# A change to a kernel

A Trainium2 kernel in Tile. Each change is traced through the code before it is run; then its result is given, and at the end why.

## The inputs

From the reference program:

~~~python
kernel_name = 'mk_adj_preln_d4_adj_128_f2ca2a'
~~~

The reference program's inputs, by name, type and shape:

~~~text
x: float32 [64, 256, 128]
adj: float32 [64, 256, 256]
L0_gnn_W: float32 [128, 128]
L0_gnn_b: float32 [128]
L1_gnn_att_w: float32 [256]
L1_gnn_att_b: float32 []
L2_gnn_W1: float32 [256, 128]
L2_gnn_b1: float32 [128]
L2_gnn_g1: float32 [128]
L2_gnn_be1: float32 [128]
L2_gnn_W2: float32 [256, 128]
L2_gnn_b2: float32 [128]
L2_gnn_g2: float32 [128]
L2_gnn_be2: float32 [128]
L3_gnn_ws0: float32 [128, 128]
L3_gnn_bs0: float32 [128]
L3_gnn_wd0: float32 [128, 128]
L3_gnn_bd0: float32 [128]
L3_gnn_wn0: float32 [128, 128]
L3_gnn_bn0: float32 [128]
L3_gnn_wu0: float32 [384, 128]
L3_gnn_bu0: float32 [128]
L3_gnn_ws1: float32 [128, 128]
L3_gnn_bs1: float32 [128]
L3_gnn_wd1: float32 [128, 128]
L3_gnn_bd1: float32 [128]
L3_gnn_wn1: float32 [128, 128]
L3_gnn_bn1: float32 [128]
L3_gnn_wu1: float32 [384, 128]
L3_gnn_bu1: float32 [128]
L3_gnn_ws2: float32 [256, 128]
L3_gnn_bs2: float32 [128]
L3_gnn_wd2: float32 [256, 128]
L3_gnn_bd2: float32 [128]
L3_gnn_wn2: float32 [256, 128]
L3_gnn_bn2: float32 [128]
L3_gnn_wu2: float32 [384, 128]
L3_gnn_bu2: float32 [128]
L3_gnn_ws3: float32 [384, 128]
L3_gnn_bs3: float32 [128]
L3_gnn_wd3: float32 [384, 128]
L3_gnn_bd3: float32 [128]
L3_gnn_wn3: float32 [384, 128]
L3_gnn_bn3: float32 [128]
L3_gnn_wu3: float32 [384, 128]
L3_gnn_bu3: float32 [128]
~~~

## The kernel

This version passes the check below. Parts that the changes do not touch are left out, as marked.

~~~python
from contextlib import ExitStack
import concourse.bass as bass
import concourse.tile as tile
from concourse import mybir
from concourse._compat import with_exitstack
from concourse.masks import make_identity
F32 = mybir.dt.float32
AF = mybir.ActivationFunctionType
ALU = mybir.AluOpType
AX = mybir.AxisListType
BF16 = mybir.dt.bfloat16
FP16 = mybir.dt.float16
P = 128
N = 256
NC = N // P
D = 128
GI = 8
GS = 4
IB, NIB = 32, 8
JB, NJB = 86, 3
NQ = P // IB
ROWS = P - IB
NT = NIB * NJB
NF = NC * NJB
CAP = 128
TB = 4
TE = 6
GAPL, GAPM, GAPE, SETL = 0.4, 0.2, 0.15, 1.0
MSGS = 4
LN_EPS = 1e-5
DEG_EPS = 1e-6
MIN_NORM = 1e-15
U_MAX = 1.0 - 2.0**-23
L2_EPS = 1e-12
SIG_MIN, SIG_MAX = -87.0, 43.0
TINY = 1e-12
def in_turn(main, side):
    got, live = [None, None], [main, side]
    while any(live):
        for n in (0, 0, 1):
            if live[n] is not None:
                try:
                    next(live[n])
                except StopIteration as e:
                    got[n], live[n] = e.value, None
    return got
class Graph:
    pass
class Clock:
    WINDOW, FED = 3.4133, 0.36
    AFTER = {"vector": 0.034, "scalar": 0.034, "gpsimd": 0.07, "tensor": 0.055, "sync": 0.06}
    SETS = {AF.Exp: "natural_log_exp_and_others", AF.Ln: "natural_log_exp_and_others"}
    SETS |= {AF.Gelu: "gelu_and_others", AF.Tanh: "gelu_and_others"}
    def __init__(self, tc):
        self.tc, self.nc = tc, tc.nc
        self.free, self.written, self.read = {}, {}, {}
        self.now = self.end = 0.0
        self.set = self.first = self.kind = self.issue = None
        self.data, self.shares, self.held = 0.0, False, [0.0, 0.0]
        self.window, self.fed, self.full = self.WINDOW, 0.0, True
    def __getattr__(self, name):
        return Engine(self, name, getattr(self.nc, name))
    def since(self, time):
        self.end = self.now = max(self.end, time)
    def cost(self, engine, name, begin, out, args, kw):
        def columns(x):
            n = 1
            for k in x.shape[1:]:
                n *= k
            return n
        n = columns(out)
        if engine == "vector":
            if name in ("tensor_reduce", "bn_stats"):
                n = columns(kw.get("in_", args[1] if len(args) > 1 else None))
            each = {"reciprocal": 0.0055, "tensor_tensor_scan": 0.002}.get(name, 0.00105)
            ends = 0.15 + 0.06 * sum(hasattr(x, "ap") and x.free_size() == 1 for x in args[2:])
            if name == "tensor_tensor" and args[1].dtype == FP16 or self.shares and name.startswith("tensor_scalar"):
                each /= 2
            elif name == "tensor_tensor_reduce":
                ends += 0.04
            ends += n * each
            return ends - 0.082, ends
        if engine == "scalar":
            func = kw.get("func", args[2] if len(args) > 2 else None)
            ends = 0.16 + n * 0.00085 + (0.04 if func else 0)
            ends += sum(0.09 for k in ("bias", "scale") if hasattr(kw.get(k), "shape"))
            if func in self.SETS and self.set != self.SETS[func]:
                self.set = self.SETS[func]
                self.tc.keep_in_program_order(self.nc.scalar.preload_act_table_set(self.set))
                ends += 1.28
            return ends - 0.1 + (0.19 if "accum_out" in kw else 0), ends + (0.2 if "accum_out" in kw else 0)
        if engine == "gpsimd":
            if len(args) > 3 and args[3] == ALU.pow:
                ends = 0.37 + 0.158 * n
            else:
                base, each = {"tensor_tensor": (0.2, 0.0021), "tensor_scalar": (0.23, 0.0031)}.get(name, (0.16, 0.0009))
                ends = base + n * each
            return ends - 0.025, ends
        if engine == "tensor":
            lhsT, rhs = ([kw.get(k, args[p]) if len(args) > p else kw[k] for p, k in ((1, "lhsT"), (2, "rhs"))])
            if name == "transpose":
                lhsT, rhs = rhs, lhsT
            rows, wide = lhsT.shape[0], columns(lhsT)
            n, kind = columns(rhs), (rows <= IB, wide <= IB)
            if name == "transpose":
                busy, ends, fed = 0.12, 0.27, 2
            elif lhsT.dtype == BF16:
                busy, ends, fed = max(0.025, n / 2400 / (4 if rows <= IB else 1)), 0.2, 1
            elif wide <= IB:
                busy, ends, fed = max(0.03, n / 600 / 4), 0.25, 4
            else:
                busy, ends, fed = max(0.22, n / 590), 0.25 + n / 800, 4
            if self.kind != kind and True in (self.kind or ()):
                busy += 0.15
            self.kind = kind
            while begin > self.window:
                self.full = self.fed > self.FED * self.WINDOW * 2400
                self.fed, self.window = 0.0, self.window + self.WINDOW
            self.fed += fed * n * rows * wide / P**2
            return (busy, ends) if self.full else (2 * busy, 1.6 * ends)
        moved = out.shape[0] * n * 1.6e-5
        return max(0.4, moved), 1.7 + moved
    def could(self, time, engine, functions, shares):
        other = functions and functions != self.set
        if shares:
            time = max(time, self.held[engine == "vector"])
        return max(time, self.free.get(engine, 0.0)) + (SETL if other else 0.0)
    fill = None
    def keep_warm(self, begin):
        lhsT, rhs, out = self.fill
        gap = begin - self.free.get("tensor", 0.0)
        n = int((gap - GAPM) / GAPE) if gap > GAPL and begin > 100 else 0
        if any(end > self.free.get("tensor", 0.0) for end, _ in self.read.get(out.name, {}).values()):
            n = 0
        for _ in range(n):
            self.tc.keep_in_program_order(
                self.nc.tensor.matmul(out, lhsT=lhsT, rhs=rhs, start=False, stop=False, skip_group_check=True)
            )
            self.fed += rhs.shape[1]
    @staticmethod
    def box(x):
        (step, n), *free = x.ap
        p, f = divmod(x.offset, step) if step else (0, x.offset)
        return x.name, (p, p + n, f, f + 1 + sum(abs(k) * (m - 1) for k, m in free))
    @staticmethod
    def shared(engine, name, ins):
        wide = [x for x in ins if x.ap[1:] and (len(x.ap) > 2 or x.ap[1][1] > 1)]
        if engine == "gpsimd":
            return bool(wide) and name in ("tensor_tensor", "tensor_copy") and max(x.free_size() for x in wide) >= P
        if engine != "vector" or any(x.name.startswith(("bank", "pagg")) for x in ins):
            return False
        if name.startswith("tensor_scalar") or name == "tensor_copy":
            return True
        two = ("tensor_tensor", "scalar_tensor_tensor", "tensor_tensor_reduce")
        return name in two and len({x.dtype for x in ins}) == 1
    @staticmethod
    def meet(a, b):
        return a[0] < b[1] and b[0] < a[1] and a[2] < b[3] and b[2] < a[3]
    def took(self, engine, name, args, kw):
        tiles = [(k, x) for k, x in (*enumerate(args), *kw.items()) if hasattr(x, "shape") and hasattr(x, "name")]
        out = kw.get("out", args[0] if args else None)
        ins = [self.box(x) for k, x in tiles if k not in (0, "out", "accum_out")]
        outs = [self.box(x) for k, x in tiles if k in (0, "out", "accum_out")]
        begin = self.now
        after = self.AFTER[engine]
        for at, of in ((self.written, ins), (self.written, outs), (self.read, outs)):
            for name_, box in of:
                for other, (end, by) in at.get(name_, {}).items():
                    if (by != engine or of is ins and engine != "tensor") and self.meet(box, other):
                        begin = max(begin, end + after)
        self.data = max(self.data, begin)
        begin = max(begin, self.free.get(engine, 0.0))
        self.shares = self.shared(engine, name, [x for k, x in tiles if k not in (0, "out", "accum_out")])
        if self.shares:
            begin = max(begin, self.held[engine == "vector"])
        self.issue = begin
        if engine == "tensor" and self.fill:
            self.keep_warm(begin)
        busy, ends = self.cost(engine, name, begin, out, args, kw)
        self.free[engine] = begin + busy
        if self.shares:
            self.held[engine == "gpsimd"] = begin + ends
        for at, of in ((self.read, ins), (self.written, outs)):
            for name_, box in of:
                at.setdefault(name_, {})[box] = begin + ends, engine
        return begin + ends
class Engine:
    def __init__(self, clock, name, engine):
        self.clock, self.name, self.engine = clock, name, engine
    def __getattr__(self, op):
        f = getattr(self.engine, op)
        def issue(*args, **kw):
            c = self.clock
            func = kw.get("func", args[2] if self.name == "scalar" and len(args) > 2 else None)
            fresh, c.fresh = not c.first, (self.name, c.SETS.get(func))
            c.end = max(c.end, c.took(self.name, op, args, kw))
            if fresh:
                c.first = *c.fresh, c.shares
            return c.tc.keep_in_program_order(f(*args, **kw))
        return issue
class Sparse:
    def __init__(self, ctx, tc, w, most):
        self.tc, self.nc, self.w, self.most = tc, tc.nc, w, most
        self.const = ctx.enter_context(tc.tile_pool(name="const", bufs=1))
        self.nc = self.clock = Clock(tc)
        self.sb = ctx.enter_context(tc.tile_pool(name="sb", bufs=2))
        psum = bass.MemoryType.PSUM
        self.free = {"ps": 7, "psa": 1}
        for name, bufs in self.free.items():
            setattr(self, name, ctx.enter_context(tc.tile_pool(name=name, bufs=bufs, space=psum)))
        self.free |= {"msg": MSGS, "pre": 3}
        self.closed = {name: [0.0] * n for name, n in self.free.items()}
    def t(self, name, shape, bufs=None, dtype=F32):
        return self.sb.tile(shape, dtype, tag=name, name=name, bufs=bufs)
    def bank(self, pool, shape=(P, NC, N)):
        yield from self.take(pool.name)
        return pool.tile(list(shape), F32, tag="bank", name="bank")
    def take(self, name):
        while not self.closed[name]:
            yield
        time = self.closed[name].pop(0)
        if time > self.clock.end:
            self.clock.since(time)
            yield
    def close(self, pool):
        self.give(pool.name)
    def give(self, name):
        self.closed[name].append(self.clock.end)
    def c(self, name, shape, dtype=F32):
        return self.const.tile(shape, dtype, tag=name, name=name)
    def column(self, name, src, out=None):
        if out is None:
            out = self.c(name, [P, 1])
        self.nc.sync.dma_start(out=out, in_=src.rearrange("(p o) -> p o", o=1))
        return out
    def row(self, name, src, out=None):
        if out is None:
            out = self.c(name, [P, src.shape[0]])
        self.nc.sync.dma_start(out=out, in_=src.rearrange("(o f) -> o f", o=1).broadcast_to([P, src.shape[0]]))
        return out
    def matrix(self, name, src, pool=None):
        k = src.shape[0] // P
        out = (pool or self.const).tile([P, k, src.shape[1]], F32, tag=name, name=name)
        self.nc.sync.dma_start(out=out, in_=src.rearrange("(k p) n -> p k n", p=P))
        return out
    def full(self, name, shape, value):
        out = self.c(name, shape)
        self.nc.vector.memset(out, value)
        return out
    def mm(self, out, pairs):
        for n, (lhsT, rhs) in enumerate(pairs):
            self.nc.tensor.matmul(out, lhsT=lhsT, rhs=rhs, start=n == 0, stop=n == len(pairs) - 1)
    def pow(self, out, base, exponent):
        self.nc.gpsimd.tensor_tensor(out, base, exponent, ALU.pow)
    def rsqrt(self, out, base, least, op=ALU.add):
        self.nc.gpsimd.tensor_scalar(out, base, least, None, op)
        self.pow(out, out, self.mhalf[:, : out.shape[1]])
    def dot(self, out, a, b):
        junk = self.t("junk", [P, D], bufs=1)
        self.nc.vector.tensor_tensor_reduce(
            out=junk, in0=a, in1=b, scale=1.0, scalar=0.0, op0=ALU.mult, op1=ALU.add, accum_out=out
        )
    @staticmethod
    def over(row, n):
        return row.rearrange("p (o d) -> p o d", o=1).to_broadcast([P, n, row.shape[1]])
    @staticmethod
    def along(col, n):
        return col.rearrange("p (k o) -> p k o", o=1).to_broadcast([P, col.shape[1], n])
    @staticmethod
    def width(j):
        return min(JB, N - j * JB)
    def ready(self, n, part):
        return self.left[part] >= n and all(self.left[other] > n - k for other, k in self.behind[part])
    def at(self, n, part):
        times = [self.when.get((other, n - k), 0.0) for other, k in [(part, 1)] + self.behind[part]]
        return max(times)
    def leave(self, n, part):
        self.left[part] = n + 1
        self.when[part, n] = self.clock.end
    def together(self, n, pieces):
        ends = []
        def piece(one):
            yield from one
            ends.append(self.clock.end)
        self.live += [[self.clock.end, n, "", piece(one), None, self.clock.end] for one in pieces]
        while len(ends) < len(pieces):
            yield
        self.clock.since(max(ends))
    def enter(self, n, old, new):
        while not self.ready(n, new):
            yield
        self.leave(n, old)
        self.clock.since(self.at(n, new))
        yield
    def setup(self):
        nc, w = self.nc, self.w
        self.ident = self.c("ident", [P, P])
        make_identity(self.tc.nc, self.ident)
        self.ones = self.full("ones", [P, P], 1.0)
        self.half = self.full("half", [P, 2 * NC], 0.5)
        self.mhalf = self.full("mhalf", [P, NT], -0.5)
        self.setup_lanes()
        self.w0 = self.matrix("w0", w["L0_gnn_W"])
        self.b0 = self.row("b0", w["L0_gnn_b"])
        self.attw = self.c("attw", [P, 2])
        self.column(None, w["L1_gnn_att_w"][D : 2 * D], self.attw[:, 0:1])
        self.column(None, w["L1_gnn_att_w"][0:D], self.attw[:, 1:2])
        self.attb = self.row("attb", w["L1_gnn_att_b"])
        self.w1 = self.matrix("w1", w["L2_gnn_W1"])
        wsum = self.c("wsum", [P, 2])
        nc.vector.tensor_reduce(wsum, self.w1, AX.X, ALU.add)
        nc.vector.tensor_scalar_mul(wsum, wsum, 1.0 / D)
        for k in range(2):
            nc.vector.tensor_scalar(self.w1[:, k, :], self.w1[:, k, :], wsum[:, k : k + 1], None, ALU.subtract)
        self.b1 = self.row("b1", w["L2_gnn_b1"])
        bsum = self.c("bsum", [P, 1])
        nc.vector.tensor_reduce(bsum, self.b1, AX.X, ALU.add)
        nc.vector.tensor_scalar_mul(bsum, bsum, -1.0 / D)
        nc.vector.tensor_scalar(self.b1, self.b1, bsum[:, 0:1], None, ALU.add)
        self.g1 = self.row("g1", w["L2_gnn_g1"])
        nc.vector.tensor_scalar_mul(self.g1, self.g1, float(D) ** 0.5)
        self.be1 = self.row("be1", w["L2_gnn_be1"])
        self.products()
        self.w2 = self.matrix("w2", w["L2_gnn_W2"])
        self.b2 = self.row("b2", w["L2_gnn_b2"])
        self.g2 = self.row("g2", w["L2_gnn_g2"])
        self.be2 = self.row("be2", w["L2_gnn_be2"])
        self.pagg = self.psa.tile([P, 2, NC, D], F32, tag="pagg", name="pagg")
        nc.vector.memset(self.pagg, 0.0)
        self.clock.fill = self.identb, self.off[:, 0], self.pagg[:, 1].rearrange("p c d -> p (c d)")
    def products(self):
        nc = self.nc
        w1, b1, g1 = self.w1, self.b1, self.g1
        turned = self.table[:, 2, 6:, :]
        pt = self.ps.tile([P, 2, D], F32, tag="bank", name="bank")
        for k in range(2):
            nc.tensor.transpose(pt[:, k, :], w1[:, k, :], self.ident)
        nc.vector.tensor_copy(turned, pt)
        col = self.c("b1col", [P, 1])
        pb = self.ps.tile([P, 4], F32, tag="bank", name="bank")
# ... lines 341 to 351 left out
        pq = self.ps.tile([P, D], F32, tag="bank", name="bank")
# ... lines 353 to 360 left out
        nc.vector.tensor_tensor(self.w1g, w1, self.over(g1, 2), ALU.mult)
    def fold(self):
        nc, w = self.nc, self.w
        self.wsd, self.bsd, self.wn, self.bu = [], [], [], []
        room = self.table.rearrange("p j i d -> p (j i d)")
        turn = 0
        def matrix(at, src):
            k = src.shape[0] // P
            out = room[:, at : at + src.shape[0]].rearrange("p (k n) -> p k n", k=k)
            nc.sync.dma_start(out=out, in_=src.rearrange("(k p) n -> p k n", p=P))
            return out
# ... lines 372 to 549 left out
        for a, of in enumerate((adj, g.adjT)):
# ... lines 551 to 570 left out
        for k, of in enumerate((g.adjT, g.adj)):
            nc.gpsimd.tensor_tensor(of, of, self.over(binv[:, k, :], NC), ALU.mult)
            yield
    def lanes(self, n, g):
# ... lines 575 to 589 left out
        at = self.t("at", [P, 2, NF])
# ... lines 591 to 610 left out
        held = self.t("held", [P, NF, CAP], bufs=1, dtype=FP16)
# ... lines 612 to 626 left out
        def block_row(i):
            c, q = divmod(i, NQ)
            rows = slice(q * IB, (q + 1) * IB)
            pr = yield from self.bank(self.ps, (P, NJB, CAP))
            for j in range(NJB):
                f = c * NJB + j
                self.mm(pr[:, j, :], [(pos[rows, f, :], own[rows, f, :])])
            yield
            nc.vector.tensor_tensor(g.hot[:, i * NJB : (i + 1) * NJB, :], pr, self.lane1, ALU.is_equal)
            yield
            self.close(self.ps)
            yield
        def targets(q):
            rows = slice(q * IB, (q + 1) * IB)
            pr = yield from self.bank(self.ps, (P, NC, NJB, IB))
            for c in range(NC):
                for j in range(NJB):
                    f = c * NJB + j
                    self.mm(pr[:, c, j, :], [(own[rows, f, :], pos[rows, f, P - IB :])])
            yield
            nc.scalar.copy(g.tgt.rearrange("p (c q j) t -> p c q j t", c=NC, q=NQ)[:, :, q, :, :IB], pr)
            yield
            self.close(self.ps)
            yield
        yield from self.together(n, [block_row(i) for i in range(NIB)] + [targets(q) for q in range(NQ)])
# ... lines 652 to 718 left out
    def layer1(self, n, g):
# ... lines 720 to 750 left out
        rows = self.t("rows", [P, 2, N])
# ... lines 752 to 761 left out
        def gate():
            for c in range(NC):
                nc.vector.tensor_scalar(z[:, c, :], ni, neg[:, c, 0:1], SIG_MAX, ALU.add, ALU.min)
                yield
            nc.scalar.activation(z, z, AF.Exp)
            yield
            nc.scalar.activation(z, z, AF.Ln, bias=1.0)
            yield
# ... lines 770 to 904 left out
        yield
    def messages(self, pre, m, rs):
        nc = self.nc
        nc.vector.tensor_tensor(m, pre, self.along(rs, D), ALU.mult)
        yield
        self.close(self.ps)
        self.give("pre")
        yield
        nc.scalar.activation(m, m, AF.Gelu)
        yield
    def squares(self, out, of):
        junk = self.t("junka", [P, N], bufs=1)[:, :D]
        self.nc.scalar.activation(junk[: of.shape[0]], of, AF.Square, accum_out=out)
    def layer2(self, n, g):
# ... lines 919 to 927 left out
        def turned():
            pt = yield from self.bank(self.ps, (P, N))
            self.mm(pt, [(self.q, hT)])
            yield
            nc.scalar.activation(t2, pt, AF.Identity, bias=self.qb)
            yield
            self.close(self.ps)
            yield
        def near_squares():
            pa = yield from self.bank(self.ps, (P, NJB, D))
            for j in range(NJB):
                w = self.width(j)
                self.mm(pa[:w, j, :], [(hT[:, j * JB : j * JB + w], self.w1[:, 0, :])])
            yield
            for j in range(NJB):
                w = self.width(j)
                self.squares(a2[:w, j : j + 1], pa[:w, j, :])
                yield
            self.close(self.ps)
            yield
        def far_squares():
            pc = yield from self.bank(self.ps, (P, NC, D + 1))
            for c in range(NC):
                self.mm(pc[:, c, :], [(hT[:, c * P : (c + 1) * P], self.w1c)])
            yield
            for c in range(NC):
                self.squares(c2[:, c : c + 1], pc[:, c, :D])
                yield
            nc.vector.scalar_tensor_tensor(c2, pc[:, :, D], self.b1sq, c2, ALU.add, ALU.add)
            yield
            self.close(self.ps)
            yield
        def diagonal():
            po = yield from self.bank(self.ps, (P, NC, D))
            for c in range(NC):
                self.mm(po[:, c, :], [(hT[:, c * P : (c + 1) * P], self.w1own)])
            yield
            nc.vector.tensor_tensor(own, po, self.over(self.b1, NC), ALU.add)
            yield
            self.close(self.ps)
            yield
            for c in range(NC):
                self.squares(var[:, NT + c : NT + c + 1], own[:, c, :])
                yield
        def sources():
            pa = yield from self.bank(self.ps, (P, NJB, D))
            for j in range(NJB):
                w = self.width(j)
                self.mm(pa[:w, j, :], [(hT[:, j * JB : j * JB + w], self.w1g[:, 0, :])])
            yield
            a = self.near
            w = self.width(NJB - 1)
            b1 = self.over(self.b1g, NJB)
            nc.vector.tensor_tensor(a[:JB, : NJB - 1], pa[:JB, : NJB - 1], b1[:JB, : NJB - 1], ALU.add)
            yield
            nc.vector.tensor_tensor(a[:w, NJB - 1], pa[:w, NJB - 1], self.b1g[:w], ALU.add)
            yield
            self.close(self.ps)
            for j in range(NJB):
                while self.gathered[j] < NC * n or not self.folded:
                    yield
                near = a[:, j].rearrange("p (o d) -> p o d", o=1).to_broadcast([ROWS, NIB, D])
                nc.sync.dma_start(out=table[:ROWS, j], in_=near)
                yield
        def targets():
            pc = yield from self.bank(self.ps, (P, NC, D))
            for c in range(NC):
                self.mm(pc[:, c, :], [(hT[:, c * P : (c + 1) * P], self.w1g[:, 1, :])])
            yield
            far = self.t("far", [P, NC * D], bufs=1)
            nc.scalar.copy(far, pc.rearrange("p c d -> p (c d)"))
            yield
            self.close(self.ps)
            while min(self.gathered) < NC * n or not self.folded:
                yield
            for q in range(NQ):
                of = self.over(far, NJB)[q * IB : (q + 1) * IB]
                rows = table[ROWS:, :, q * NC : (q + 1) * NC].rearrange("p j c d -> p j (c d)")
                nc.sync.dma_start(out=rows, in_=of)
                yield
        yield from self.together(n, [turned(), near_squares(), far_squares()])
        yield from self.enter(n, "layer2", "pairs")
        def adjacent(js):
            pt = yield from self.bank(self.ps)
            for k, j in enumerate(js):
                w = self.width(j)
                for c in range(NC):
                    nc.tensor.transpose(pt[:w, k, c * P : (c + 1) * P], g.adj[:, c, j * JB : j * JB + w], self.ident)
            yield
            for k, j in enumerate(js):
# ... lines 1018 to 1039 left out
        def far():
            for q in range(NQ):
                of = c2[q * IB : (q + 1) * IB].rearrange("p (o c) -> p o c", o=1).to_broadcast([IB, NJB, NC])
                nc.scalar.copy(entries[P - IB :, :, q::NQ, 2 * IB], of)
                yield
        yield from self.together(n, [f(js) for f in (adjacent, sums) for js in ((0, 1), (2,))] + [far()])
        g.wgt = self.t("wgt", [P, NT, IB], bufs=2)
        def entries_of(t0):
            pq = yield from self.bank(self.ps, (P, TE, 2 * IB + 1))
            for t in range(t0, t0 + TE):
                i, j = divmod(t, NJB)
                self.mm(pq[:, t - t0, :], [(g.hot[:, t, :], entries[:, j, i, :])])
            yield
            tgt = g.tgt[:, t0 : t0 + TE, :]
            nc.vector.tensor_tensor(g.wgt[:, t0 : t0 + TE, :], pq[:, :, :IB], tgt[:, :, :IB], ALU.mult)
            yield
            own2 = self.t("own2", [P, TE, IB + 1])
            nc.vector.tensor_tensor(own2, pq[:, :, IB:], tgt, ALU.mult)
            yield
            self.close(self.ps)
            nc.vector.tensor_reduce(var[:, t0 : t0 + TE], own2, AX.X, ALU.add)
            yield
        yield from self.together(n, [entries_of(t0) for t0 in range(0, NT, TE)] + [sources(), targets(), diagonal()])
        rs = self.t("rs2", [P, NT + NC])
        nc.vector.tensor_scalar(rs, var, 0.0, D * LN_EPS, ALU.max, ALU.add)
        yield
        nc.scalar.activation(rs, rs, AF.Ln)
        yield
        std = self.t("std", [P, NT])
        nc.scalar.activation(std, rs[:, :NT], AF.Exp, scale=0.5)
        yield
        nc.scalar.activation(rs, rs, AF.Exp, scale=-0.5)
        yield
        pt = yield from self.bank(self.ps, (P, P))
        nc.tensor.transpose(pt[:NT], std, self.ident)
        yield
        stdT = self.t("stdT", [NT, P])
        nc.scalar.copy(stdT, pt[:NT])
        yield
        self.close(self.ps)
        nc.sync.dma_start(out=g.hot[JB : JB + 1], in_=stdT)
        yield
        yield from self.enter(n, "pairs", "messages")
        g.sums = 0
        pagg = self.pagg[:, 0]
        def own_messages():
            for c in range(NC):
                nc.vector.scalar_tensor_tensor(
                    own[:, c, :], own[:, c, :], rs[:, NT + c : NT + c + 1], self.g1, ALU.mult, ALU.mult
                )
                yield
            nc.vector.tensor_tensor(own, own, self.over(self.be1, NC), ALU.add)
            yield
            nc.scalar.activation(own, own, AF.Gelu)
            yield
        def block_sums(c, j):
            ts = [(c * NQ + q) * NJB + j for q in range(NQ)]
            yield from self.take("pre")
            pre = yield from self.bank(self.ps, (P, TB, CAP))
            for q, t in enumerate(ts):
                self.mm(pre[:, q, :], [(g.hot[:, t, :], table[:, j, q * NC + c, :])])
            self.gathered[j] += 1
            yield
            yield from self.take("msg")
            m = self.t("msg", [P, TB, D], bufs=MSGS)
            yield from self.messages(pre, m, rs[:, ts[0] : ts[-1] + 1 : NJB])
            g.sums += 1
            for q, t in enumerate(ts):
                nc.tensor.matmul(
                    pagg[q * IB : (q + 1) * IB, c, :],
                    lhsT=g.wgt[:, t, :],
                    rhs=m[:, q, :],
                    start=g.sums == 1,
                    stop=g.sums == NC * NJB,
                    skip_group_check=True,
                )
            self.give("msg")
            yield
        yield from self.together(n, [block_sums(c, j) for j in range(NJB) for c in range(NC)] + [own_messages()])
        while not self.ready(n, "update"):
            yield
        agg = self.t("agg", [P, NC, D], bufs=1)
# ... lines 1122 to 1128 left out
        for c in range(NC):
            nc.tensor.transpose(pt[:, c * P : (c + 1) * P], agg[:, c, :], self.ident)
        yield
        aggT = self.t("aggT", [P, N], bufs=1)
# ... lines 1133 to 1154 left out
    def layer3(self, n, g):
# ... lines 1156 to 1159 left out
        for k in range(4):
            if k == 2:
                yield from self.enter(n, "layer3", "end")
            ins = {0: [0], 1: [1], 2: [2, 1], 3: [3, 1, 0]}[k]
            psd = yield from self.bank(self.ps)
# ... lines 1165 to 1173 left out
            if k < 3:
# ... lines 1175 to 1179 left out
                yield
                f.append(self.t(f"f{k + 1}", [P, N], bufs=2 if k < 2 else 1))
                nc.scalar.activation(f[-1], po, AF.Tanh, bias=self.bu[k])
                yield
                self.close(self.ps)
                yield
            else:
                po = yield from self.bank(self.ps, (P, NC, D))
                for c in range(NC):
# ... lines 1189 to 1202 left out
        yield
        nc.sync.dma_start(out=g.out.rearrange("(c p) d -> p c d", p=P), in_=xo)
        yield
    def load(self, n, g, x, adj, out):
        nc = self.nc
        g.x, g.adj, g.out = self.t("x", [P, NC, D]), self.t("adj", [P, NC, N], bufs=7), out[n]
        nc.sync.dma_start(out=g.adj, in_=adj[n].rearrange("(c p) n -> p c n", p=P))
        nc.sync.dma_start(out=g.x, in_=x[n].rearrange("(c p) d -> p c d", p=P))
        yield
    def run(self, x, adj, out, B):
        def point(one):
            at = []
            while hasattr(one, "gi_frame") and one.gi_frame:
                at.append((one.gi_code.co_name, one.gi_frame.f_lineno))
                one = one.gi_yieldfrom
            return tuple(at)
        first = {}
        layers = {
            "load": (lambda n, g: self.load(n, g, x, adj, out), "load"),
            "adjacency": (self.adjacency, "adjacency"),
            "scaled": (self.scaled, "scaled"),
            "layer0": (self.layer0, "layer0"),
            "lanes": (self.lanes, "hot"),
            "layer1": (self.layer1, "map"),
            "layer2": (self.layer2, "update"),
            "layer3": (self.layer3, "end"),
        }
        self.behind = {
            "load": [("end", 7), ("layer0", 2)],
            "adjacency": [("load", 0), ("layer0", 2), ("end", 6)],
            "scaled": [("pairs", 0)],
            "layer0": [("adjacency", 0), ("map", 3)],
            "lanes": [("load", 0), ("places", 2)],
            "places": [("hot", 2)],
            "hot": [("messages", 3), ("pairs", 3)],
# ... lines 1238 to 1242 left out
            "messages": [],
            "update": [("end", 2)],
            "layer3": [("update", 0), ("scaled", 0)],
            "end": [],
        }
        graphs = [Graph() for _ in range(B)]
        clock = self.clock
        loaded = self.load(0, graphs[0], x, adj, out)
        next(loaded)
        self.setup()
        self.left = dict.fromkeys(self.behind, 0)
        self.when = {}
        begun = dict.fromkeys(layers, 0)
        lead = {}
        live = self.live = [[clock.end, -1, "", self.fold(), None, clock.end]]
        live.append([clock.end, 0, "load", loaded, "load", clock.end])
        begun["load"] = 1
        while self.left["end"] < B:
            for name, (layer, last) in layers.items():
                n = begun[name]
                if n < B and self.ready(n, name):
                    live.append([self.at(n, name), n, name, layer(n, graphs[n]), last, self.at(n, name)])
                    begun[name] += 1
            points = [point(one[3]) for one in live]
            begin = [clock.could(one[0] + lead.get(p, 0.0), *first.get(p, (None, None, False))) for one, p in zip(live, points)]
            soon = min(begin) + 0.05
            k = min((k for k in range(len(live)) if begin[k] <= soon), key=lambda k: (live[k][1], begin[k]))
            one = live[k]
            clock.now, clock.end = min(one[0], one[5]), one[0]
            clock.data = 0.0
            clock.first = clock.issue = None
            over = next(one[3], live) is live
            if clock.first:
                first[points[k]] = clock.first
                lead[points[k]] = clock.data - one[0]
                one[5] = clock.issue
            else:
                one[5] = clock.end
            one[0] = max(clock.end, one[0] + 0.02)
            if over:
                clock.end = one[0]
                live.remove(one)
                if one[4]:
                    self.leave(one[1], one[4])
class Dense:
    def __init__(self, ctx, tc, w):
        self.tc, self.nc, self.w = tc, tc.nc, w
        self.const = ctx.enter_context(tc.tile_pool(name="const", bufs=1))
        self.sb = ctx.enter_context(tc.tile_pool(name="sb", bufs=2))
        self.pair = ctx.enter_context(tc.tile_pool(name="pair", bufs=1))
        self.big = ctx.enter_context(tc.tile_pool(name="big", bufs=2))
        self.ps = ctx.enter_context(tc.tile_pool(name="ps", bufs=4, space=bass.MemoryType.PSUM))
        self.psr = ctx.enter_context(tc.tile_pool(name="psr", bufs=2, space=bass.MemoryType.PSUM))
        self.setup()
    def t(self, name, shape, pool=None, bufs=None):
        return (pool or self.sb).tile(shape, F32, tag=name, name=name, bufs=bufs)
    def kept(self, name, shape):
        return self.t(name, shape, bufs=1)
    def bank(self):
        return self.ps.tile([P, NC, N], F32, tag="bank", name="bank")
    def c(self, name, shape):
        return self.const.tile(shape, F32, tag=name, name=name)
    def column(self, name, src):
        out = self.c(name, [P, 1])
        self.nc.sync.dma_start(out=out, in_=src.rearrange("(p o) -> p o", o=1))
        return out
    def row(self, name, src, out=None):
        if out is None:
            out = self.c(name, [P, src.shape[0]])
        self.nc.sync.dma_start(out=out, in_=src.rearrange("(o f) -> o f", o=1).broadcast_to([P, src.shape[0]]))
        return out
    def matrix(self, name, src):
        k = src.shape[0] // P
        out = self.c(name, [P, k, src.shape[1]])
        self.nc.sync.dma_start(out=out, in_=src.rearrange("(k p) n -> p k n", p=P))
        return out
    def full(self, name, shape, value):
        out = self.c(name, shape)
        self.nc.vector.memset(out, value)
        return out
    def setup(self):
# ... lines 1324 to 1329 left out
        self.w0 = self.matrix("w0", w["L0_gnn_W"])
        self.b0 = self.row("b0", w["L0_gnn_b"])
        self.attw = self.c("attw", [P, 2])
        nc.sync.dma_start(out=self.attw[:, 0:1], in_=w["L1_gnn_att_w"][0:D].rearrange("(p o) -> p o", o=1))
        nc.sync.dma_start(out=self.attw[:, 1:2], in_=w["L1_gnn_att_w"][D : 2 * D].rearrange("(p o) -> p o", o=1))
        self.attb = self.row("attb", w["L1_gnn_att_b"])
        self.w1 = self.matrix("w1", w["L2_gnn_W1"])
        wsum = self.c("wsum", [P, 2])
# ... lines 1338 to 1342 left out
        pb = self.bank()
        nc.tensor.matmul(pb[:, 0, 0:1], lhsT=self.ones[:, :P], rhs=self.b1, start=True, stop=True)
        nc.vector.scalar_tensor_tensor(self.b1, pb[:, 0, 0:1], -1.0 / D, self.b1, ALU.mult, ALU.add)
        self.g1 = self.column("g1", w["L2_gnn_g1"])
# ... lines 1347 to 1369 left out
    def mm(self, out, pairs):
        for n, (lhsT, rhs) in enumerate(pairs):
            self.nc.tensor.matmul(out, lhsT=lhsT, rhs=rhs, start=n == 0, stop=n == len(pairs) - 1)
    def pow(self, out, base, exponent):
        self.nc.gpsimd.tensor_tensor(out, base, exponent, ALU.pow)
    def rsqrt(self, out, x, tmp):
        nc = self.nc
        nc.scalar.activation(out, x, AF.Sqrt)
        yield
        nc.vector.reciprocal(out, out)
        yield
        nc.gpsimd.tensor_tensor(tmp, x, out, ALU.mult)
        yield
        nc.vector.scalar_tensor_tensor(tmp, tmp, -0.5, out, ALU.mult, ALU.mult)
        nc.vector.scalar_tensor_tensor(out, tmp, 1.5, out, ALU.add, ALU.mult)
    def normalize(self, out, x, relu=False):
        nc = self.nc
        part = self.t("lnpart", [P, NC, 8])
# ... lines 1388 to 1402 left out
        for c in range(NC):
            if relu:
                nc.vector.tensor_scalar(out[:, c, :D], out[:, c, :D], rs[:, c : c + 1], 0.0, ALU.mult, ALU.max)
            else:
                nc.vector.tensor_scalar_mul(out[:, c, :D], out[:, c, :D], rs[:, c : c + 1])
    def pre_norm(self, x, ones=False):
        nc = self.nc
        h = self.t("h1" if ones else "h", [P, NC, D + ones])
        if ones:
            nc.vector.memset(h[:, :, D:], 1.0)
        yield from self.normalize(h, x, relu=True)
# ... lines 1414 to 1421 left out
    def spread(self, out, cols):
        for c, col in enumerate(cols):
            self.mm(out[:, c * P : (c + 1) * P], [(col.to_broadcast([P, P]), self.ident)])
# ... lines 1425 to 1456 left out
    def layer1(self, x, adjT):
        nc = self.nc
        F = NC * N
# ... lines 1460 to 1599 left out
    def dot(self, out, a, b, junk):
        self.nc.vector.tensor_tensor_reduce(
            out=junk, in0=a, in1=b, scale=1.0, scalar=0.0, op0=ALU.mult, op1=ALU.add, accum_out=out
        )
# ... lines 1604 to 1637 left out
    def layer2_messages(self, adj_rows, front):
# ... lines 1639 to 1642 left out
        def summed(i0, z, ab):
            for g in range(GI):
                self.dot(agg[:, i0 + g : i0 + g + 1], z[:, g, :], ab[:, g, :], junk)
                if g % 2:
                    yield
        before = None
        for i0 in range(0, N, GI):
# ... lines 1650 to 1652 left out
            for g0 in range(0, GI, GS):
                pr = self.psr.tile([P, GS, N], F32, tag="pr", name="pr")
# ... lines 1655 to 1666 left out
    def layer2_tail(self, front, agg):
# ... lines 1668 to 1685 left out
        return xo
    def inverse_norms(self, rows, name):
        nc = self.nc
        s = self.t("l2s", [P, NC])
# ... lines 1690 to 1704 left out
    def layer3(self, x, adj, adjT, rinv, cinv):
# ... lines 1706 to 1745 left out
        return xo
    def load(self, b, x, adj, x_dram, adj_dram):
        self.nc.sync.dma_start(out=x, in_=x_dram[b].rearrange("(c p) d -> p c d", p=P))
        self.nc.sync.dma_start(out=adj, in_=adj_dram[b].rearrange("(c p) n -> p c n", p=P))
# ... lines 1750 to 1765 left out
    def messages(self, b, adj_dram, front):
        def adj_rows(i0):
            return adj_dram[b, i0 : i0 + GI, :].rearrange("(o g) n -> o g n", o=1).broadcast_to([P, GI, N])
        return self.layer2_messages(adj_rows, front[0])
    def tail(self, b, out, front, agg):
        x = yield from self.layer2_tail(front[0], agg)
        x = yield from self.layer3(x, *front[1])
        self.nc.sync.dma_start(out=out[b].rearrange("(c p) d -> p c d", p=P), in_=x)
@with_exitstack
def net_kernel(ctx: ExitStack, tc: tile.TileContext, ins, out: bass.AP):
    x, adj = ins["x"], ins["adj"]
    B = x.shape[0]
    nc = tc.nc
    kept = ctx.enter_context(tc.tile_pool(name="kept", bufs=1))
    most = kept.tile([P, NF], F32, tag="most", name="most")
# ... lines 1781 to 1783 left out
    one = kept.tile([P, 2], F32, tag="one", name="one")
    nc.vector.tensor_reduce(one[:, 0:1], most, AX.X, ALU.max)
    nc.gpsimd.partition_all_reduce(one[:, 1:2], one[:, 0:1], P, bass.bass_isa.ReduceOp.max)
    over = kept.tile([P, 1], mybir.dt.int32, tag="over", name="over")
# ... lines 1788 to 1798 left out
_INS = ["x", "adj", "L0_gnn_W", "L0_gnn_b", "L1_gnn_att_w", "L1_gnn_att_b"]
_INS += [f"L2_gnn_{n}" for n in ("W1", "b1", "g1", "be1", "W2", "b2", "g2", "be2")]
_INS += [f"L3_gnn_{n}{i}" for i in range(4) for n in ("ws", "bs", "wd", "bd", "wn", "bn", "wu", "bu")]
def kernel(**inputs):
# ... lines 1803 to 1806 left out
    arrays, args = {}, {}
    for name in _INS:
        a = _np.atleast_1d(_np.ascontiguousarray(inputs[name]))
        arrays[f"in_{name}_dram"] = a
        args[name] = nc.dram_tensor(f"in_{name}_dram", a.shape, mybir.dt.from_np(a.dtype), kind="ExternalInput").ap()
    out = nc.dram_tensor("out_0_dram", inputs["x"].shape, F32, kind="ExternalOutput").ap()
# ... lines 1813 to 1817 left out
~~~

## The check

Each version is built for the chip and then run in the instruction-level simulator with its race detector on. The run must end, and the outputs must be finite and agree with the reference within bounds. A version can fail by a data race, a semaphore race, a deadlock, NaN or inf, wrong values, a read of memory that it has not written, or a refusal by the build. The simulator fills memory that was never written with NaN and refuses most reads of bytes that still belong to an earlier tile. Tile gives a tile its slot at its first write; tiles of one tag take their slots in the order in which the code first writes them, while other ready work may be reordered; a deadlock over slots is found when the kernel is built.

## Change 1, to the kernel above

~~~diff
--- before.py
+++ after.py
@@ -25,6 +25,7 @@
 CAP = 128
 TB = 4
 TE = 6
+PERIOD = 53.0
 GAPL, GAPM, GAPE, SETL = 0.4, 0.2, 0.15, 1.0
 MSGS = 4
 LN_EPS = 1e-5
@@ -57,6 +58,7 @@
         self.now = self.end = 0.0
         self.set = self.first = self.kind = self.issue = None
         self.data, self.shares, self.held = 0.0, False, [0.0, 0.0]
+        self.row = None
         self.window, self.fed, self.full = self.WINDOW, 0.0, True
     def __getattr__(self, name):
         return Engine(self, name, getattr(self.nc, name))
@@ -88,12 +90,14 @@
                 self.set = self.SETS[func]
                 self.tc.keep_in_program_order(self.nc.scalar.preload_act_table_set(self.set))
                 ends += 1.28
-            return ends - 0.1 + (0.19 if "accum_out" in kw else 0), ends + (0.2 if "accum_out" in kw else 0)
+            if "accum_out" in kw:
+                return ends - 0.01, ends + 0.2
+            return max(ends - 0.1, 0.21), ends
         if engine == "gpsimd":
             if len(args) > 3 and args[3] == ALU.pow:
                 ends = 0.37 + 0.158 * n
             else:
-                base, each = {"tensor_tensor": (0.2, 0.0021), "tensor_scalar": (0.23, 0.0031)}.get(name, (0.16, 0.0009))
+                base, each = {"tensor_tensor": (0.27, 0.0021), "tensor_scalar": (0.31, 0.0031)}.get(name, (0.16, 0.0009))
                 ends = base + n * each
             return ends - 0.025, ends
         if engine == "tensor":
@@ -101,27 +105,40 @@
             if name == "transpose":
                 lhsT, rhs = rhs, lhsT
             rows, wide = lhsT.shape[0], columns(lhsT)
-            n, kind = columns(rhs), (rows <= IB, wide <= IB)
+            n = columns(rhs)
             if name == "transpose":
-                busy, ends, fed = 0.12, 0.27, 2
+                busy, ends, fed = 0.11, 0.27, 2
             elif lhsT.dtype == BF16:
-                busy, ends, fed = max(0.025, n / 2400 / (4 if rows <= IB else 1)), 0.2, 1
+                busy, ends, fed = max(0.025, n / 2400), 0.2, 1
+                if rows <= IB:
+                    row, self.row = self.row, self.box(lhsT)[1][0]
+                    busy = 0.055 if self.row == row and n > IB else 0.025 if self.row == row else 0.012
             elif wide <= IB:
                 busy, ends, fed = max(0.03, n / 600 / 4), 0.25, 4
             else:
                 busy, ends, fed = max(0.22, n / 590), 0.25 + n / 800, 4
-            if self.kind != kind and True in (self.kind or ()):
-                busy += 0.15
-            self.kind = kind
             while begin > self.window:
                 self.full = self.fed > self.FED * self.WINDOW * 2400
                 self.fed, self.window = 0.0, self.window + self.WINDOW
             self.fed += fed * n * rows * wide / P**2
             return (busy, ends) if self.full else (2 * busy, 1.6 * ends)
-        moved = out.shape[0] * n * 1.6e-5
-        return max(0.4, moved), 1.7 + moved
-    def could(self, time, engine, functions, shares):
+        within = args[1] if len(args) > 1 else kw["in_"]
+        moved = max(out.shape[0] * n * 1.6e-5, 0.4 if "dram" in within.name else 0.62)
+        return moved, 1.6 + moved
+    @staticmethod
+    def tiling(name, args, kw):
+        lhsT, rhs = [kw.get(k, args[p]) if len(args) > p else kw[k] for p, k in ((1, "lhsT"), (2, "rhs"))]
+        if name == "transpose":
+            return False, False
+        return lhsT.shape[0] <= IB, lhsT.free_size() <= IB
+    def turn(self, kind):
+        if kind is None or self.kind is None or kind == self.kind:
+            return 0.0
+        return (0.095 if True in kind else 0.0) + (0.14 if True in self.kind else 0.0)
+    def could(self, time, engine, functions, shares, kind=None):
         other = functions and functions != self.set
+        if engine == "tensor":
+            return max(time, self.free.get(engine, 0.0) + self.turn(kind))
         if shares:
             time = max(time, self.held[engine == "vector"])
         return max(time, self.free.get(engine, 0.0)) + (SETL if other else 0.0)
@@ -173,6 +190,9 @@
         self.shares = self.shared(engine, name, [x for k, x in tiles if k not in (0, "out", "accum_out")])
         if self.shares:
             begin = max(begin, self.held[engine == "vector"])
+        if engine == "tensor":
+            begin = max(begin, self.free.get(engine, 0.0) + self.turn(self.tiling(name, args, kw)))
+            self.kind = self.tiling(name, args, kw)
         self.issue = begin
         if engine == "tensor" and self.fill:
             self.keep_warm(begin)
@@ -193,9 +213,11 @@
             c = self.clock
             func = kw.get("func", args[2] if self.name == "scalar" and len(args) > 2 else None)
             fresh, c.fresh = not c.first, (self.name, c.SETS.get(func))
-            c.end = max(c.end, c.took(self.name, op, args, kw))
+            end = c.took(self.name, op, args, kw)
+            if self.name != "sync":
+                c.end = max(c.end, end)
             if fresh:
-                c.first = *c.fresh, c.shares
+                c.first = *c.fresh, c.shares, c.kind if self.name == "tensor" else None
             return c.tc.keep_in_program_order(f(*args, **kw))
         return issue
 class Sparse:
@@ -278,14 +300,18 @@
         self.left[part] = n + 1
         self.when[part, n] = self.clock.end
     def together(self, n, pieces):
+        yield from self.begun(n, pieces)
+    def begun(self, n, pieces):
         ends = []
         def piece(one):
             yield from one
             ends.append(self.clock.end)
-        self.live += [[self.clock.end, n, "", piece(one), None, self.clock.end] for one in pieces]
-        while len(ends) < len(pieces):
-            yield
-        self.clock.since(max(ends))
+        self.live += [[self.clock.end, n, "", piece(one), None, self.clock.end, None, None] for one in pieces]
+        def joined():
+            while len(ends) < len(pieces):
+                yield
+            self.clock.since(max(ends))
+        return joined()
     def enter(self, n, old, new):
         while not self.ready(n, new):
             yield
@@ -1059,7 +1085,8 @@
             self.close(self.ps)
             nc.vector.tensor_reduce(var[:, t0 : t0 + TE], own2, AX.X, ALU.add)
             yield
-        yield from self.together(n, [entries_of(t0) for t0 in range(0, NT, TE)] + [sources(), targets(), diagonal()])
+        filled = self.begun(n, [sources(), targets()])
+        yield from self.together(n, [entries_of(t0) for t0 in range(0, NT, TE)] + [diagonal()])
         rs = self.t("rs2", [P, NT + NC])
         nc.vector.tensor_scalar(rs, var, 0.0, D * LN_EPS, ALU.max, ALU.add)
         yield
@@ -1079,6 +1106,7 @@
         self.close(self.ps)
         nc.sync.dma_start(out=g.hot[JB : JB + 1], in_=stdT)
         yield
+        yield from filled
         yield from self.enter(n, "pairs", "messages")
         g.sums = 0
         pagg = self.pagg[:, 0]
@@ -1216,6 +1244,8 @@
                 at.append((one.gi_code.co_name, one.gi_frame.f_lineno))
                 one = one.gi_yieldfrom
             return tuple(at)
+        def due(one):
+            return one[1] * PERIOD - tail.get(one[6], 0.0)
         first = {}
         layers = {
             "load": (lambda n, g: self.load(n, g, x, adj, out), "load"),
@@ -1254,27 +1284,33 @@
         self.when = {}
         begun = dict.fromkeys(layers, 0)
         lead = {}
-        live = self.live = [[clock.end, -1, "", self.fold(), None, clock.end]]
-        live.append([clock.end, 0, "load", loaded, "load", clock.end])
+        tail, begun_at = {}, {}
+        live = self.live = [[clock.end, -1, "", self.fold(), None, clock.end, None, None]]
+        live.append([clock.end, 0, "load", loaded, "load", clock.end, None, None])
         begun["load"] = 1
         while self.left["end"] < B:
             for name, (layer, last) in layers.items():
                 n = begun[name]
                 if n < B and self.ready(n, name):
-                    live.append([self.at(n, name), n, name, layer(n, graphs[n]), last, self.at(n, name)])
+                    live.append([self.at(n, name), n, name, layer(n, graphs[n]), last, self.at(n, name), None, None])
                     begun[name] += 1
-            points = [point(one[3]) for one in live]
-            begin = [clock.could(one[0] + lead.get(p, 0.0), *first.get(p, (None, None, False))) for one, p in zip(live, points)]
+            for one in live:
+                if one[6] is None:
+                    one[6] = point(one[3])
+                    one[7] = lead.get(one[6], 0.0), first.get(one[6], (None, None, False))
+            begin = [clock.could(one[0] + one[7][0], *one[7][1]) for one in live]
             soon = min(begin) + 0.05
-            k = min((k for k in range(len(live)) if begin[k] <= soon), key=lambda k: (live[k][1], begin[k]))
+            k = min((k for k in range(len(live)) if begin[k] <= soon), key=lambda k: (due(live[k]), begin[k]))
             one = live[k]
+            p, one[6] = one[6], None
+            begun_at.setdefault(one[1], []).append((p, one[0]))
             clock.now, clock.end = min(one[0], one[5]), one[0]
             clock.data = 0.0
             clock.first = clock.issue = None
             over = next(one[3], live) is live
             if clock.first:
-                first[points[k]] = clock.first
-                lead[points[k]] = clock.data - one[0]
+                first[p] = clock.first
+                lead[p] = clock.data - one[0]
                 one[5] = clock.issue
             else:
                 one[5] = clock.end
@@ -1284,6 +1320,9 @@
                 live.remove(one)
                 if one[4]:
                     self.leave(one[1], one[4])
+                    if one[4] == "end":
+                        for p, time in begun_at.pop(one[1]):
+                            tail[p] = clock.end - time
 class Dense:
     def __init__(self, ctx, tc, w):
         self.tc, self.nc, self.w = tc, tc.nc, w
~~~

### Trace

1. The diff, hunk by hunk.
 - `PERIOD = 53.0`: a constant of the Python scheduler. `self.row = None`: a field of the timing model.
 - `cost`: new figures for ScalarE, GpSimd, TensorE and DMA. It reads `self.box(lhsT)` and `within.name`.
 - `tiling`, `turn`, `could`, `took`: the switch of PE tile shape becomes a delay before issue.
 - `issue`: a DMA no longer advances `c.end`; `c.first` gets a fourth item.
 - `together` is split into `begun`, which starts the pieces, and a join generator.
 - `layer2`: `sources()` and `targets()` are started apart and joined by `yield from filled`. This touches `table`, `self.near`, tag `far`, PSUM tag `bank`, `g.hot`, `rs2`, `std`, `stdT`.
 - `run`: entries of `live` grow to eight items, points are cached, and priority becomes `(due(live[k]), begin[k])`. This can reorder emission for every tag.

2. Does any model code raise while the kernel is built? `tiling("matmul", args, kw)` with `mm`'s call has `len(args)` 1, so it takes `kw["lhsT"]` and `kw["rhs"]`. A transpose has three positional arguments, so `args[1]` and `args[2]` exist. `within = args[1] if len(args) > 1 else kw["in_"]` meets only `dma_start(out=..., in_=...)` calls in the printed lines. The DRAM names are `in_..._dram`, and `box` already returns `x.name` for access patterns. `turn(None)` returns 0.0 before testing `True in kind`. `turn`, `tiling` and `row` are real attributes, so `Clock.__getattr__` does not catch them.

3. Are the lists consistent? `begun` appends `[end, n, "", piece, None, end, None, None]`, and the two initial entries and the layer entries also have eight items. `could(one[0] + one[7][0], *one[7][1])` receives three defaults or four recorded items, and `kind=None` covers the shorter case. `due` closes over `tail`, assigned before the while loop calls it. The local dict `begun` and the method `self.begun` are separate names. Closed.

4. Is `begun` itself a generator, so that nothing would start until joined? Its `yield`s are all inside the nested `piece` and `joined`, so it is a plain function. `self.live += ...` runs at once, and `filled` is only the join. `together` does `yield from self.begun(n, pieces)`, which keeps its old meaning.

5. Can block sums read `table` before it is filled? `sources` issues three DMAs and `targets` four, each after the `gathered` wait. `yield from filled` stands before `enter(n, "pairs", "messages")` and before the `block_sums` pieces exist. Every read of `table[:, j, q * NC + c, :]` is therefore emitted after the writes, and Tile orders the data. Closed by `yield from filled`.

6. Can the fill overwrite the previous graph's table? For n = 0 the threshold is 0, and `self.folded` is needed. For n = 1, `gathered[j]` must be 2; for n = 5, 10. It is incremented after the matmuls that read column j are emitted, so the DMA is recorded as a later write. The threshold lines are unchanged.

7. Does `rs` still need anything from the two moved pieces? `rs` reads `var`. Its writers are `entries_of` (0 to 23) and `diagonal` (`NT + c`), both still in the `together` before it. `sources` writes `self.near` and `table`; `targets` writes `far` and `table`. Neither writes `var`.

8. The `rs2`, `std`, `stdT` writes may now come before the previous graph has gathered. Is there a slot for `rs2`, with two buffers? Graph n enters `pairs` only when `left["pairs"] >= n`, so graph n-1 has passed `enter(n-1, "pairs", "messages")`. That call needs `left["messages"] >= n-1`, hence n-2 has left messages. At n = 2, the slot wanted is graph 0's, whose messages are over. `g.wgt` follows the same bound.

9. `far` has one buffer. Could graph n+1 write it before graph n's four DMAs are emitted? Graph n leaves `pairs` only after `filled`, and n+1's `targets` begin after its own entry into `pairs`. The same gate covers `self.near`. Closed.

10. The stdT DMA may now precede the table DMAs on the sync queue. It writes `g.hot[JB : JB + 1]` after all `entries_of` matmuls of the graph are emitted, since the `together` joined them. The table DMAs wait for matmuls of graph n-1, emitted earlier by the `gathered` loop. No cycle forms. No new partition start or dtype appears: both ends of each DMA are unchanged.

11. Can the bank waits lock? `sources` and `targets` close their bank before waiting on `gathered`, so the transpose of `std` can take one. Block sums hold a `pre` token and a bank while awaiting `msg`, which is returned by blocks already past `messages`. A spinning piece has its time raised by 0.02, so it falls outside `soon` in the end and does not starve others.

12. The new priority is the harder question. `due` is `n * PERIOD - tail`, and `tail[p]` is larger for an earlier code point, so among one graph's pieces an earlier stage now outranks a later one. Before, equal `n` and equal `begin` gave the first list entry.

13. Test on `own2`, two slots, four `entries_of` pieces. Each piece writes `wgt`, writes `own2`, then reduces. If three `own2` writes were emitted before the first reduce, the third would need a slot released by a later VectorE instruction, and program order would close a cycle. No token guards this tag.

14. Do the model times produce that? `g.hot` takes the F32 `stdT` by a sync DMA; no cast is possible there, so the matmuls run at F32 cost: 6 × 0.22 = 1.32 µs per piece on TensorE. VectorE needs about 0.35 + 0.36 + 0.36 = 1.07 µs per piece, so piece A normally reaches its reduce before piece B's matmuls end. Three waiting pieces need about 2.6 µs or more of VectorE held by more urgent work, such as graph n-1's messages at roughly 0.6 µs per block. Those blocks are themselves paced by 4 × 0.22 = 0.88 µs of TensorE. With an empty `tail` (until the first graph ends) the old tie order holds. The deadlock is possible but not shown by these numbers.

15. The other one-buffer tags have explicit gates: `agg` and `aggT` by `ready(n, "update")`, `f3` by `enter(n, "layer3", "end")`; `msg` and `pre` have tokens. The hidden bodies of adjacent, sums, layer1 and part of `behind` cannot be tested for the same inversion.

16. Does dropping DMA times from `c.end` remove a real wait? `c.end` feeds only the timing model and the Python scheduler's times, those of `closed` among them. The dependencies come from Tile's tracking, which by design generates all semaphores. No data order is lost, so races and wrong values have no source.

17. Weighing: the restructured join is sound. The remaining risk is a slot deadlock at build through the stage-first priority, with `own2` the most exposed, and it depends on a pile-up that the TensorE pacing tends to prevent. The riskiest new access, the early start of the table fill, is closed by `yield from filled`. A pass is the likelier forecast, with deadlock as the alternative.

Verdict before the run: it passes the check (chance of passing: 64 in 100).

### Result

The version deadlocked.

~~~text
DeadlockException: Deadlock detected!
Tile own2_3494 (needed by I-3495, InstTensorTensor from kernel.py::221) is waiting for a slot of tag 'own2' (without tag= or offset=, a tile's tag is its name) of pool 'sb' (bufs=2); all of that tag's slots are held by own2_3383, own2_3486.
If the tiles on a line above must be live at the same time, raise bufs= for their tag or give some of them another tag.
  line 1852, in kernel: with tile.TileContext(nc) as tc:
~~~

## Trying a fix

Step 13 found this: own2_3494, needed by I-3495, is a third product while own2_3383 and own2_3486 hold both slots (bufs=2), their reduces not yet emitted. The new due() ordering permits it. Each product and its reduce can be emitted together; that needs neither space nor tokens.

~~~diff
--- before.py
+++ after.py
@@ -1082,5 +1082,4 @@
             own2 = self.t("own2", [P, TE, IB + 1])
             nc.vector.tensor_tensor(own2, pq[:, :, IB:], tgt, ALU.mult)
-            yield
             self.close(self.ps)
             nc.vector.tensor_reduce(var[:, t0 : t0 + TE], own2, AX.X, ALU.add)
~~~

Without the yield, no other piece can emit between an own2 product and its reduce, so a later product waits only for VectorE work already ahead of it. Slots, SBUF bytes and arithmetic stay the same, and the bank is returned after its last read. The schedule shifts slightly. The remaining risk is the same inversion on a tag in left-out lines, such as those of adjacent, sums or layer1, which this deadlock could have hidden. Chance of passing: 77 in 100.

The patched version passed the check.

The pass confirms that emitting the reduce straight after the product removes this deadlock, for the check; the patched version was not run on a chip. It cures the fault under any priority and gives up the chance to emit another piece's work between the two. "waits only for VectorE work already ahead of it" holds for the slot alone; the product also waits for its matmuls into `pq`. The risk named in left-out lines was a guess.

## Why change 1 failed

A slot is freed only after its tile's last use, and `keep_in_program_order` fixes each engine's order as the generators emit it. So if a tile's last use comes after a `yield`, another piece's first write of that tag can be emitted ahead of it. When every slot is held and the use that would free one is queued behind that write, or depends on work that is, neither can run. The earlier key `(live[k][1], begin[k])` ranked one graph's candidates by start time, ties going to the older piece in the list. That habit favoured draining; it was no guarantee.

On a chip. The build stops while the instructions are being ordered, so no program exists and nothing reaches a chip.

The trace in hindsight. Steps 12 and 13 reached the mechanism: an earlier stage outranks a later one, and "No token guards this tag." Step 14 then dismissed it: "The deadlock is possible but not shown by these numbers."

Its arithmetic recounts correctly, but the only competing VectorE work it timed was graph n-1's messages. `due` also lets a later graph's early stages, with large `tail`, go ahead of a reduce, and `diagonal` and other stages share the engine. A modelled average is no bound on how many pieces wait; the printed code had no bound of two for `own2`, whereas `msg` and `pre` have `take` and `give`.

Step 15 is too broad in saying that the other one-buffer tags have explicit gates: `junka` has one buffer and no gate, and is harmless because one instruction writes each of its tiles and nothing reads it.

Step 17 repeated the error by calling the pile-up something pacing "tends to prevent". The early table fill, its named riskiest access, is still present in the patched version.

To carry over. When a change reorders how concurrent generators emit work into a fixed program order, check every tag whose slot is held across a yield: can a new first write be emitted ahead of the last use that must free its slot, with that use queued behind the write or dependent on it? If so, bound the tiles open at once to its bufs by a count or a gate, raise bufs to cover them, or, where the work allows, emit the write and the last use with no yield between them. Where the new priority favours starting a tile over releasing one, modelled engine pacing does not replace that.
